# A change to a kernel

A Trainium2 kernel in Tile for eight cores. Each change is traced through the code before it is run; then its result is given, and at the end why.

## The inputs

From the reference program:

~~~python
kernel_name = 'mk_adaln_d1_jaxref_r8_0d9c51'
~~~

The reference program's inputs, by name, type and shape, before any split over the cores:

~~~text
L0_attn_x: bfloat16 [2, 1024, 256]
L0_attn_Wq: bfloat16 [256, 256]
L0_attn_bq: bfloat16 [256]
L0_attn_Wk: bfloat16 [256, 256]
L0_attn_bk: bfloat16 [256]
L0_attn_Wv: bfloat16 [256, 256]
L0_attn_bv: bfloat16 [256]
L0_attn_Wo: bfloat16 [256, 256]
L0_attn_bo: bfloat16 [256]
L0_ffn_gate_w: bfloat16 [32, 256]
L0_ffn_w1: bfloat16 [32, 256, 176]
L0_ffn_w2: bfloat16 [32, 176, 256]
L0_ffn_w3: bfloat16 [32, 256, 176]
L0_ffn_sw1: bfloat16 [256, 352]
L0_ffn_sw2: bfloat16 [352, 256]
L0_ffn_sw3: bfloat16 [256, 352]
L0_c: bfloat16 [2, 256]
L0_wmod: bfloat16 [256, 1536]
~~~

## The kernel

This version passes the check below. Parts that the changes do not touch are left out, as marked.

~~~python
import numpy as np
import concourse.bass as bass
import concourse.tile as tile
from concourse import mybir
import ml_dtypes
BF = mybir.dt.bfloat16
F32 = mybir.dt.float32
ACTF = mybir.ActivationFunctionType
ALU = mybir.AluOpType
AX = mybir.AxisListType
GROUPS = [list(range(8))]
NE = 32
NI = 176
CAP = 256.0
TINY = float(np.finfo(np.float32).tiny)
def input_shard_spec():
    ax = ("core_a", "core_b", "hbm")
    return {
        "L0_attn_x": (None, ax, None),
        "L0_attn_Wq": (None, ax),
        "L0_attn_Wk": (None, ax),
        "L0_attn_Wv": (None, ax),
        "L0_attn_bq": (ax,),
        "L0_attn_bk": (ax,),
        "L0_ffn_w1": (ax, None, None),
        "L0_ffn_w3": (ax, None, None),
    }
# ... lines 28 to 57 left out
    ident = np.eye(128, dtype=np.float32)
    neg = -30000.0
    mkk = np.tril(np.full((128, 128), neg, np.float32), -1)
# ... lines 61 to 69 left out
def kernel(tc, ins, outs):
# ... lines 71 to 80 left out
    with ExitStack() as st:
        sb = st.enter_context(tc.sbuf_pool(name="sb", bufs=1))
        wk = st.enter_context(tc.sbuf_pool(name="wk", bufs=2))
        ps = st.enter_context(tc.psum_pool(name="ps", bufs=1))
        BANK = 2048
        def scores_tile(name):
            return ps.tile([128, 1024], F32, name=name, tag="S", bufs=2, offset=0)
        def hidden_tile(name):
            return ps.tile([128, 1024], F32, name=name, tag="hh", bufs=3, offset=0)
        def bank(name, tag, k, bufs=1, dt=F32):
            return ps.tile([128, 512 if dt == F32 else 1024], dt, name=name, tag=tag, bufs=bufs, offset=k * BANK)
        def coll(dst, src, **kw):
            with tc.collective(replica_groups=GROUPS, shared_outs=[dst], sems=1) as cc:
                (r,) = cc.sems
                inc = cc.remote_dma_broadcast_einops(dst, src, remote_sem=r, **kw)
                cc.wait_inc(r, inc, acquire=[dst])
        wz = sb.tile([128, 512], BF, name="wz")
        nc.vector.memset(wz[:], 0.0)
        xo = sb.tile([128, 2, 256], BF, name="xo")
        nc.sync.dma_start(out=xo[:], in_=x.rearrange("b p d -> p b d"))
        c2 = sb.tile([2, 256], BF, name="c2")
        nc.scalar.dma_start(out=c2[:], in_=ins["L0_c"][:, :])
        mats = sb.tile([128, 6, 128], BF, name="mats")
        nc.sync.dma_start(out=mats[:], in_=mats_d[:, :, :])
        ident, mkk, ones, tri, sel, mkq = [mats[:, i, :] for i in range(6)]
        wmod = sb.tile([128, 2, 1536], BF, name="wmod")
        wmsrc = ins["L0_wmod"].rearrange("(j p) m -> p j m", p=128)
        nc.sync.dma_start(out=wmod[:, :, 0:512], in_=wmsrc[:, :, 0:512])
        auxl = sb.tile([128, 128], BF, name="auxl")
        nc.vector.memset(auxl[:], 0.0)
        brow = sb.tile([1, 2, 32], BF, name="brow")
        wqkv = sb.tile([128, 3, 2, 32], BF, name="wqkv")
# ... lines 113 to 116 left out
        w13m = sb.tile([128, 2, 4, 2, NI], BF, name="w13m")
        w13src = [ins["L0_ffn_" + n].rearrange("e (p j) i -> p e j i", j=2) for n in ["w1", "w3"]]
        pid = nc.sync.partition_id()
        auxr = sb.tile([128, 1024], BF, name="auxr")
        nc.vector.memset(auxr[:], 0.0)
        nc.sync.dma_start(out=auxr[0:7, :], in_=auxr_d[bass.ds(pid, 1), :, :].rearrange("g p t -> p (g t)"))
        wo = sb.tile([128, 2, 256], BF, name="wo")
        bvc = sb.tile([128, 2], BF, name="bvc")
        bor = sb.tile([1, 256], BF, name="bor")
        gw = sb.tile([32, 256], BF, name="gw")
        cwt = sb.tile([128, 2, 16], F32, name="cwt")
        negi = sb.tile([128, 32], F32, name="negi")
        def load_small(_):
            return [
                nc.sync.dma_start(out=w13m[:, 1], in_=w13src[1]),
                nc.sync.dma_start(out=wmod[:, :, 512:1536], in_=wmsrc[:, :, 512:1536]),
                nc.sync.dma_start(out=wo[:], in_=ins["L0_attn_Wo"].rearrange("(j p) m -> p j m", p=128)),
                nc.sync.dma_start(out=bvc[:], in_=ins["L0_attn_bv"].rearrange("(j p) -> p j", p=128)),
                nc.sync.dma_start(out=bor[:], in_=ins["L0_attn_bo"].rearrange("(o m) -> o m", o=1)),
                nc.sync.dma_start(out=gw[:], in_=ins["L0_ffn_gate_w"][:, :]),
                nc.sync.dma_start(out=cwt[:], in_=cw_d[bass.ds(pid, 1), :, :, :].rearrange("g p a k -> p (g a) k")),
                nc.sync.dma_start(out=negi[:], in_=negi_d[:, :]),
            ]
        w13 = [sb.tile([128, 4, 8, 352], BF, name="w13q%d" % q) for q in range(2)]
        w13o = [sb.tile([128, 4, 352], BF, name="w13o%d" % q) for q in range(2)]
        w2s = sb.tile([128, 47, 256], BF, name="w2s")
        sw13 = sb.tile([128, 2, 2, 352], BF, name="sw13")
        w2flat = ins["L0_ffn_w2"].rearrange("e i d -> (e i) d").rearrange("(p c) d -> p c d", c=44)
        def load_shared(_):
            return [nc.sync.dma_start(out=sw13[:, wi], in_=ins["L0_ffn_" + n].rearrange("(p j) i -> p j i", j=2))
                    for wi, n in enumerate(["sw1", "sw3"])] + [
                nc.sync.dma_start(out=w2s[:, 44:46, :], in_=ins["L0_ffn_sw2"][0:256, :].rearrange("(c p) d -> p c d", p=128)),
                nc.sync.dma_start(out=w2s[0:96, 46, :], in_=ins["L0_ffn_sw2"][256:352, :])]
        def load_w2(q):
            c = slice(0, 11) if q == 0 else slice(11, 44)
            return [nc.sync.dma_start(out=w2s[:, c, :], in_=w2flat[:, c, :])]
        def own_w13(q, wi, copy):
            for j in range(2):
                copy(out=w13o[q][:, 2 * wi + j, :].rearrange("p (e k c) -> p e k c", e=4, k=4),
                     in_=w13m[:, wi, :, j, :].rearrange("p e (k c) -> p e k c", k=4)[:, :, :, 22 * q:22 * q + 22])
        def send_w13(q, wi, n=1):
            coll(w13[q][:, 2 * wi:2 * wi + 2 * n], w13o[q][:, 2 * wi:2 * wi + 2 * n], repeat="R p a f -> S p a R f")
        mrk = sb.tile([1, 8], BF, name="mrk")
        def gated(slot, src, loads):
            m = nc.gpsimd.tensor_copy(out=mrk[:, slot:slot + 1], in_=src)
            for fn, i in loads:
                for d in fn(i):
                    tc.add_manual_dep(d.ins, m.ins.name, mybir.DependencyInfo(mybir.DependencyClass.Sync, mybir.DependencyReason.DATA), reason="weights behind the exchange")
        done = {}
        heap = []
        def start(t, gen):
            heap.append([t, len(heap), gen])
        def run():
            waiting = []
            now = 0.0
            while heap or waiting:
# ... lines 173 to 180 left out
                if isinstance(r, str):
                    if r in done:
                        heap.append([now, i, gen])
                    else:
                        waiting.append((r, i, gen))
                elif r is not None:
                    heap.append([now + r, i, gen])
                for w in [w for w in waiting if w[0] in done]:
                    waiting.remove(w)
                    heap.append([now, w[1], w[2]])
        def half(name, dt=F32, late=False):
            t = bank(name, "ml", 7) if late else bank(name, "m", 5, 3)
            return t[:] if dt == F32 else t[:].bitcast(dt)
        st.enter_context(tc.manual_schedule())
        junk = sb.tile([1, 8], F32, name="junk")
        nc.vector.memset(junk[:], 0.0)
        nc.scalar.activation(junk[:], junk[:], ACTF.Tanh)
        mhalf = sb.tile([128, 8], F32, name="mhalf")
        nc.vector.memset(mhalf[:], -0.5)
        wqp = sb.tile([128, 2, 128], BF, name="wqp")
        nc.vector.memset(wqp[:], 0.0)
        vau, kz = [], []
        for b in range(2):
            v = sb.tile([128, 8, 2, 17], BF, name="vau%d" % b)
            nc.vector.memset(v[:], 1.0)
            vau.append(v)
            kz.append(sb.tile([128, 2, 1024], BF, name="kz%d" % b))
        nc.gpsimd.memset(kz[0][:], 0.0)
        th = sb.tile([2, 256], F32, name="th")
        nc.scalar.dma_start(out=auxl[0:7, :], in_=auxl_d[:, :])
        nc.scalar.activation(th[:], c2[:], ACTF.Tanh, scale=0.5)
        nc.scalar.dma_start(out=w13m[:, 0], in_=w13src[0])
        sc = sb.tile([2, 256], BF, name="sc")
        def rstd(dst, var):
            nc.vector.tensor_scalar_add(out=dst, in0=var, scalar1=1e-5)
            nc.gpsimd.tensor_tensor(out=dst, in0=dst, in1=mhalf[:, 0:dst.shape[1]], op=ALU.pow)
        def warm(n):
            pw = half("pw")
            for i in range(n):
                nc.tensor.matmul(pw, lhsT=wz[:, 0:128], rhs=wz[:], start=True, stop=True)
        stt = sb.tile([128, 2, 6], F32, name="stt")
        mv = sb.tile([128, 2, 2], F32, name="mv")
        rs = sb.tile([128, 2], F32, name="rs")
# ... lines 224 to 227 left out
        rstd(rs[:], mv[:, :, 1])
        nc.gpsimd.memset(kz[1][:], 0.0)
        nc.vector.scalar_tensor_tensor(out=th[:], in0=th[:], scalar=1.0, in1=c2[:], op0=ALU.add, op1=ALU.mult)
        nc.vector.tensor_scalar_mul(out=sc[:], in0=th[:], scalar1=0.5)
        warm(7)
        ptp = half("ptp", BF)
        for j in range(2):
            nc.tensor.transpose(ptp[:, 4 * j:4 * j + 2], sc[:, j * 128:(j + 1) * 128], ident[0:2, 0:2])
        scT = sb.tile([128, 2, 2], BF, name="scT")
        nc.vector.tensor_copy(out=scT[:], in_=ptp[:, 0:8].rearrange("p (j k) -> p j k", j=2)[:, :, 0:2])
        xn = sb.tile([128, 2, 256], BF, name="xn")
        for b in range(2):
            nc.vector.tensor_scalar(out=xn[:, b, :], in0=xo[:, b, :], scalar1=mv[:, b, 0:1], scalar2=rs[:, b:b + 1], op0=ALU.subtract, op1=ALU.mult)
        pm1 = half("pm1")
        for k in range(4):
            for j in range(2):
                nc.tensor.matmul(pm1[:, 2 * k:2 * k + 2], lhsT=wmod[:, j, k * 128:(k + 1) * 128], rhs=scT[:, j, :], start=j == 0, stop=j == 1)
        sac = sb.tile([128, 2, 2], F32, name="sac")
        cac = sb.tile([128, 2, 2], F32, name="cac")
        pm1v = pm1[:, 0:8].rearrange("p (k j r) -> p k j r", k=2, j=2)
        nc.vector.tensor_copy(out=sac[:], in_=pm1v[:, 0])
        nc.vector.tensor_scalar_add(out=cac[:], in0=pm1v[:, 1], scalar1=1.0)
        scB = sb.tile([128, 2, 2, 128], BF, name="scB")
        for j in range(2):
            nc.gpsimd.tensor_copy(out=scB[:, j], in_=scT[:, j, :].unsqueeze(2).to_broadcast([128, 2, 128]))
        hTall = []
        for b in range(2):
            pt = half("pt", BF)
            hTo = sb.tile([128, 2, 128], BF, name="hTo%d" % b)
            for j in range(2):
                nc.tensor.transpose(pt[:, j * 128:(j + 1) * 128], xn[:, b, j * 128:(j + 1) * 128], ident)
            for j in range(2):
                if b == 0:
                    nc.vector.tensor_scalar(out=hTo[:, j, :], in0=pt[:, j * 128:(j + 1) * 128], scalar1=cac[:, j, b:b + 1], scalar2=sac[:, j, b:b + 1], op0=ALU.mult, op1=ALU.add)
                else:
                    nc.scalar.activation(hTo[:, j, :], pt[:, j * 128:(j + 1) * 128], ACTF.Identity, scale=cac[:, j, b:b + 1], bias=sac[:, j, b:b + 1])
            ha = sb.tile([128, 8, 256], BF, name="hTall%d" % b)
            hTall.append((ha, hTo))
        def gather_h(b):
            ha, hTo = hTall[b]
            coll(ha[:], hTo[:].rearrange("p j t -> p (j t)"), repeat="R p f -> S p R f")
# ... lines 269 to 279 left out
        auxt = sb.tile([128, 1024], BF, name="auxt")
        for hf in range(2):
            cs = slice(hf * 512, hf * 512 + 512)
            paux = scores_tile("paux")
            nc.tensor.matmul(paux[:, 0:512], lhsT=auxl[:, :], rhs=auxr[:, cs], start=True, stop=True)
            nc.scalar.copy(auxt[:, cs], paux[:, 0:512])
        gab = sb.tile([128, 2, 2, 256], F32, name="gab")
        sbc = sb.tile([128, 2, 2], F32, name="sbc")
        cbc = sb.tile([128, 2, 2], F32, name="cbc")
        gT = sb.tile([128, 2, 32], BF, name="gT")
        bvf = sb.tile([128, 2], F32, name="bvf")
        gs = sb.tile([128, 2, 256], F32, name="gs")
        g2 = sb.tile([128, 2, 256], F32, name="g2")
        def gains(gi, off):
            pg = half("pg", late=gi == 1)
            for b in range(2):
                for j in range(2):
                    nc.tensor.matmul(pg[:, b * 256:(b + 1) * 256], lhsT=scB[:, j, b], rhs=wmod[:, j, off:off + 256], start=j == 0, stop=j == 1)
            pgv = pg.rearrange("p (b d) -> p b d", b=2)
            if gi == 0:
                nc.vector.tensor_scalar_mul(out=g2[:], in0=pgv, scalar1=2.0)
                yield 1.0
            else:
                nc.scalar.activation(g2[:], pgv, ACTF.Copy, scale=2.0)
                yield "h2T1"
                yield 0.4
            nc.vector.tensor_scalar(out=gs[:], in0=g2[:], scalar1=0.0, scalar2=-0.5, op0=ALU.is_ge, op1=ALU.add)
            yield 1.0 + 0.6 * gi
            nc.vector.scalar_tensor_tensor(out=g2[:], in0=g2[:], scalar=-1.0, in1=g2[:], op0=ALU.mult, op1=ALU.max)
            yield 1.0 + 0.6 * gi
            nc.vector.scalar_tensor_tensor(out=gab[:, gi], in0=g2[:], scalar=0.5, in1=gs[:], op0=ALU.max, op1=ALU.mult)
            done["gains%d" % gi] = 1
        def mod2():
            yield from gains(0, 512)
        def mod2b():
            pm2 = half("pm2")
            for k, off in enumerate([768, 1024]):
                for jd in range(2):
                    for j in range(2):
                        nc.tensor.matmul(pm2[:, (2 * k + jd) * 2:(2 * k + jd) * 2 + 2],
                                         lhsT=wmod[:, j, off:off + 256].rearrange("p (q j) -> p j q", j=2)[:, jd, :],
                                         rhs=scT[:, j, :], start=j == 0, stop=j == 1)
            pm2v = pm2[:, 0:8].rearrange("p (k j r) -> p k j r", k=2, j=2)
            nc.vector.tensor_copy(out=sbc[:], in_=pm2v[:, 0])
            nc.vector.tensor_scalar_add(out=cbc[:], in0=pm2v[:, 1], scalar1=1.0)
            yield 0.8
            pgt = half("pgt", BF)
            for j in range(2):
                nc.tensor.transpose(pgt[:, j * 32:(j + 1) * 32], gw[:, :].rearrange("e (q j) -> e j q", j=2)[:, j, :], ident[0:32, 0:32])
            nc.vector.tensor_copy(out=gT[:], in_=pgt[:, 0:64].rearrange("p (j e) -> p j e", j=2))
            yield 0.8
            nc.vector.tensor_copy(out=bvf[:], in_=bvc[:])
            done["mod2"] = 1
        def mod3():
            yield "exp1"
            yield 0.05
            yield from gains(1, 1280)
        ENG = [mybir.EngineType.PE, mybir.EngineType.Activation, mybir.EngineType.DVE]
        qT = [sb.tile([128, 1024], BF, name="qk%d" % b) for b in range(2)]
        kT = kz
        sq = [sb.tile([128, 1024], BF, name="sq%d" % b) for b in range(2)]
        oks = [sb.tile([1, 1], mybir.dt.int32, name="ok%d" % b) for b in range(2)]
        def qkv(b):
            ha = hTall[b][0]
            pqks = []
            for hf in range(2):
                cs = slice(hf * 512, hf * 512 + 512)
                pqk = half("pqk")
                if b == 0:
                    nc.tensor.matmul(pqk, lhsT=auxl[:, :], rhs=auxr[:, cs], start=True, stop=False)
                for j in range(2):
                    nc.tensor.matmul(pqk.rearrange("p (r t) -> p r t", r=4), lhsT=wqp[:, j, :],
                                     rhs=ha[:, 4 * hf:4 * hf + 4, j * 128:(j + 1) * 128], start=b == 1 and j == 0, stop=j == 1)
                if b == 0:
                    nc.vector.tensor_copy(out=qT[b][:, cs], in_=pqk)
                    nc.scalar.copy(kT[b][0:32, 0, cs], pqk[64:96, :])
                    pqks.append(pqk)
                else:
                    nc.vector.tensor_tensor(out=qT[b][:, cs], in0=pqk, in1=auxt[:, cs], op=ALU.add)
                yield 0.7
            if b == 0:
                for hf in range(2):
                    cs = slice(hf * 512, hf * 512 + 512)
                    nc.vector.tensor_copy(out=kT[b][32:64, 1, cs], in_=pqks[hf][96:128, :])
            else:
                for h in range(2):
                    nc.gpsimd.tensor_copy(out=kT[b][32 * h:32 * h + 32, h, :], in_=qT[b][64 + 32 * h:96 + 32 * h, :])
            pv = half("pv")
            for t in range(8):
                for j in range(2):
                    nc.tensor.matmul(pv[:, t * 32:(t + 1) * 32], lhsT=ha[:, t, j * 128:(j + 1) * 128], rhs=wqkv[:, 2, j], start=j == 0, stop=j == 1)
            nc.vector.tensor_copy(out=vau[b][:, :, :, 0:16], in_=pv[:, 0:256].rearrange("p (t h r) -> p t h r", t=8, h=2))
            done["qkv%d" % b] = 1
        def scores_ok(b):
            yield "qkv%d" % b
            nc.vector.tensor_tensor(out=sq[b][:], in0=qT[b][:], in1=qT[b][:], op=ALU.mult)
            yield 1.2
            pn = half("pn")
            for t in range(8):
                nc.tensor.matmul(pn[:, t * 4:t * 4 + 4], lhsT=sq[b][:, t * 128:(t + 1) * 128], rhs=sel[:, 0:4], start=True, stop=True)
            mx = sb.tile([128, 2], BF, name="mx%d" % b)
            nc.vector.tensor_reduce(out=mx[:], in_=pn[:, 0:32].rearrange("p (t w h) -> p w t h", w=2, h=2), axis=AX.XY, op=ALU.max)
            yield 1.2
            for w in range(2):
                nc.tensor.matmul(pn[0:1, 128 + w * 128:256 + w * 128], lhsT=mx[:, w:w + 1], rhs=ident, start=True, stop=True)
            m1 = sb.tile([1, 2], F32, name="m1%d" % b)
            nc.vector.tensor_reduce(out=m1[:], in_=pn[0:1, 128:384].rearrange("p (w t) -> p w t", w=2), axis=AX.X, op=ALU.max)
            nc.vector.scalar_tensor_tensor(out=m1[:, 0:1], in0=m1[:, 0:1], scalar=1.0, in1=m1[:, 1:2], op0=ALU.mult, op1=ALU.mult)
            nc.vector.tensor_scalar(out=oks[b][:], in0=m1[:, 0:1], scalar1=57600.0, scalar2=None, op0=ALU.is_le)
            done["ok%d" % b] = 1
        def true_max(b, sp):
            mcol = wk.tile([128, 8, 128], BF, name="mcol", bufs=1)
            nc.vector.memset(mcol[:], 0.0)
            for h in range(2):
                for qi in range(8):
                    n = (qi + 1) * 128
                    mf = wk.tile([128, 2], F32, name="mf")
                    for c0 in range(0, n, 512):
                        w = min(512, n - c0)
                        nc.tensor.matmul(sp[:, 0:w], lhsT=qT[b][:, qi * 128:(qi + 1) * 128], rhs=kT[b][:, h, c0:c0 + w], start=True, stop=True)
                        if c0 + w == n:
                            nc.vector.tensor_tensor(out=sp[:, w - 128:w], in0=sp[:, w - 128:w], in1=mkq, op=ALU.add)
                        nc.vector.tensor_reduce(out=mf[:, c0 // 512:c0 // 512 + 1], in_=sp[:, 0:w], axis=AX.X, op=ALU.max)
                    if n > 512:
                        nc.vector.tensor_tensor(out=mf[:, 0:1], in0=mf[:, 0:1], in1=mf[:, 1:2], op=ALU.max)
                    c = 32 * h + 20
                    nc.vector.tensor_copy(out=mcol[:, qi, c:c + 1], in_=mf[:, 0:1])
                    nc.vector.tensor_tensor(out=mcol[:, qi, c + 1:c + 2], in0=mf[:, 0:1], in1=mcol[:, qi, c:c + 1], op=ALU.subtract)
            for hf in range(2):
                for t in range(4):
                    nc.tensor.matmul(sp[:, t * 128:(t + 1) * 128], lhsT=mcol[:, 4 * hf + t, :], rhs=ident, start=True, stop=True)
                hs = slice(hf * 512, hf * 512 + 512)
                nc.vector.tensor_tensor(out=qT[b][:, hs], in0=qT[b][:, hs], in1=sp[:, 0:512], op=ALU.subtract)
        def attend_true_max(b, ctx, pcs):
            sp = half("tm")
            true_max(b, sp)
            cx = wk.tile([64, 1024], BF, name="cx", bufs=1)
            nc.vector.memset(cx[:], 0.0)
            for c in range(2):
                for h in range(2):
                    for ki in range(4 * c + 4):
# ... lines 421 to 426 left out
                        p = wk.tile([128, 1024], BF, name="pTs", tag="pT%d" % (7 + ki % 2), bufs=1)
# ... lines 428 to 434 left out
            for h in range(2):
                rlf = wk.tile([128, 8], F32, name="rlf")
# ... lines 437 to 439 left out
        ctxs = [sb.tile([128, 8, 32], BF, name="ctx%d" % b) for b in range(2)]
        COMBOS = [[(0, 0)], [(0, 1), (0, 7)], [(0, 2), (0, 6)], [(0, 3), (0, 5)], [(0, 4), (1, 4)],
                  [(1, 0)], [(1, 1), (1, 7)], [(1, 2), (1, 6)], [(1, 3), (1, 5)]]
        VALUES = [[(0, 0)], [(0, 1), (0, 7)], [(0, 2), (0, 6)], [(0, 3), (0, 5)], [(0, 4)],
                  [(1, 0), (1, 4)], [(1, 1), (1, 7)], [(1, 2), (1, 6)], [(1, 3), (1, 5)]]
        def attend(b):
            q, ctx = qT[b], ctxs[b]
            yield "qkv%d" % b
            if b:
                yield "exp0"
                yield "ok1"
                okr = nc.values_load(oks[1][0:1, 0:1], engines=[mybir.EngineType.PE, mybir.EngineType.DVE])
                with tc.If(okr < 1):
                    true_max(1, half("tm"))
            pT = {}
            pcv = []
            def scores(ci):
                sp = scores_tile("sp")
                off = 0
                for h, ki in COMBOS[ci]:
                    n = 1024 - ki * 128
                    c0 = 0
                    while c0 < n:
                        w = min(n - c0, 512 - (off + c0) % 512)
                        first = c0 == 0
                        nc.tensor.matmul(sp[:, off + c0:off + c0 + w], lhsT=kT[b][:, h, ki * 128:(ki + 1) * 128],
                                         rhs=q[:, ki * 128 + c0:ki * 128 + c0 + w], start=True, stop=not first)
                        if first:
                            nc.tensor.matmul(sp[:, off:off + 128], lhsT=ident, rhs=mkk, start=False, stop=True)
                        c0 += w
                    off += n
                p = wk.tile([128, 1024], BF, name="pT%d" % ci, tag="pT%d" % ci, bufs=1)
                nc.scalar.activation(p[:, 0:off], sp[:, 0:off], ACTF.Exp, scale=0.25)
                off = 0
                for h, ki in COMBOS[ci]:
                    pT[(h, ki)] = p[:, off:off + 1024 - ki * 128]
                    off += 1024 - ki * 128
            left = [[ki + 1 for ki in range(8)] for _ in range(2)]
            def values(h, ki):
                for qi in range(ki, 8):
                    left[h][qi] -= 1
                    nc.tensor.matmul(pcv[h][:, qi, :], lhsT=pT[(h, ki)][:, (qi - ki) * 128:(qi - ki + 1) * 128],
                                     rhs=vau[b][:, ki, h, :], start=False, stop=not any(map(sum, left)))
            for ci in range(9):
                scores(ci)
                yield 0.95
                if ci == 2:
                    if b:
                        yield "ctx0"
                    pctx = bank("pctx", "pctx", 4)
                    pcv += [pctx[:, 136 * h:136 * h + 136].rearrange("p (t r) -> p t r", t=8) for h in range(2)]
                    nc.tensor.matmul(pctx[:, 0:272], lhsT=wz[:, 0:128], rhs=wz[:, 0:272], start=True, stop=False)
                if ci > 1:
                    for h, ki in VALUES[ci - 2]:
                        values(h, ki)
            done["exp%d" % b] = 1
            for ci in (7, 8):
                yield 0.1 if b else 0.95
                for h, ki in VALUES[ci]:
                    values(h, ki)
            pv4 = pctx[:, 0:272].rearrange("p (h t r) -> p t h r", h=2, t=8)
            rl = wk.tile([128, 8, 2], F32, name="rl")
            nc.vector.reciprocal(out=rl[:], in_=pv4[:, :, :, 16])
# ... lines 503 to 511 left out
        x1 = sb.tile([128, 2, 256], F32, name="x1")
        h2T = [sb.tile([128, 2, 128], BF, name="h2T%d" % b) for b in range(2)]
        wg = [sb.tile([128, 32], F32, name="wg%d" % b) for b in range(2)]
        wrep = [sb.tile([128, 128], BF, name="wrep%d" % b) for b in range(2)]
        cna = [sb.tile([128, 8, 32], BF, name="cna%d" % b) for b in range(2)]
        def mid(b):
            yield "ctx%d" % b
            cr = sb.tile([128, 8, 32], BF, name="cr%d" % b)
            coll(cr[:], ctxs[b][:], rearrange="R p S f -> S p R f")
            if b == 0:
                send_w13(1, 0, 2)
            else:
                done["cr1"] = 1
            yield 1.6 + 1.8 * b
            cT = sb.tile([128, 256], BF, name="cT%d" % b)
            pct = half("pct", BF, late=b == 1)
            for j in range(2):
                nc.tensor.transpose(pct[:, j * 128:(j + 1) * 128], cr[:, 4 * j:4 * j + 4, :].rearrange("p r f -> p (r f)"), ident)
            yield "mod2"
            for j in range(2):
                nc.vector.tensor_scalar_add(out=cT[:, j * 128:(j + 1) * 128], in0=pct[:, j * 128:(j + 1) * 128], scalar1=bvf[:, j:j + 1])
            yield 0.7 + 1.9 * b
            po = half("po", late=b == 1)
            nc.tensor.matmul(po[:, 0:256], lhsT=ones[0:1, :], rhs=bor[:, :], start=True, stop=False)
            for j in range(2):
                nc.tensor.matmul(po[:, 0:256], lhsT=cT[:, j * 128:(j + 1) * 128], rhs=wo[:, j, :], start=False, stop=j == 1)
            xx = x1[:, b, :]
            nc.vector.tensor_tensor(out=xx, in0=po[:, 0:256], in1=gab[:, 0, b, :], op=ALU.mult)
            nc.vector.tensor_tensor(out=xx, in0=xx, in1=xo[:, b, :], op=ALU.add)
            stt = sb.tile([128, 6], F32, name="sttb%d" % b)
            mv = sb.tile([128, 2], F32, name="mvb%d" % b)
            rs = sb.tile([128, 1], F32, name="rsb%d" % b)
# ... lines 544 to 548 left out
            xn2 = sb.tile([128, 2, 128], BF, name="xn2%d" % b)
            nc.vector.tensor_scalar(out=xn2[:].rearrange("p j q -> p q j"), in0=xx, scalar1=mv[:, 0:1], scalar2=rs[:], op0=ALU.subtract, op1=ALU.mult)
            yield 1.3 + 0.3 * b
            pt2 = half("pt2", BF, late=b == 1)
            for j in range(2):
                nc.tensor.transpose(pt2[:, j * 128:(j + 1) * 128], xn2[:, j, :], ident)
            for j in range(2):
                nc.vector.tensor_scalar(out=h2T[b][:, j, :], in0=pt2[:, j * 128:(j + 1) * 128],
                                        scalar1=cbc[:, j, b:b + 1], scalar2=sbc[:, j, b:b + 1], op0=ALU.mult, op1=ALU.add)
            done["h2T%d" % b] = 1
            yield 0.9 + 0.8 * b
            plg = half("plg", late=b == 1)
            for j in range(2):
                nc.tensor.matmul(plg[:, 0:32], lhsT=h2T[b][:, j, :], rhs=gT[:, j, :], start=j == 0, stop=j == 1)
            ew = sb.tile([128, 32], F32, name="ew%d" % b)
            mk = sb.tile([128, 32], BF, name="mk%d" % b)
            m8 = sb.tile([128, 8], F32, name="m8%d" % b)
            nm = sb.tile([128, 1], F32, name="nm%d" % b)
            ssum = sb.tile([128, 1], F32, name="ssum%d" % b)
            key = sb.tile([128, 32], F32, name="key%d" % b)
            nc.vector.tensor_reduce(out=nm[:], in_=plg[:, 0:32], axis=AX.X, op=ALU.max, negate=True)
            nc.scalar.activation(ew[:], plg[:, 0:32], ACTF.Exp, bias=nm[:], accum_out=ssum[:])
            done["ew%d" % b] = 1
# ... lines 572 to 576 left out
            nc.vector.max(out=m8[:], in_=key[:])
            nc.vector.tensor_scalar(out=mk[:], in0=key[:], scalar1=m8[:, 5:6], scalar2=None, op0=ALU.is_ge)
            yield 1.6
            pcn = half("pcn", late=b == 1)
            nc.tensor.matmul(pcn[:, 0:32], lhsT=ones, rhs=mk[:], start=True, stop=True)
            nc.tensor.matmul(pcn[:, 32:64], lhsT=tri, rhs=mk[:], start=True, stop=True)
            cnt = sb.tile([128, 32], BF, name="cnt%d" % b)
            bas = sb.tile([128, 32], F32, name="bas%d" % b)
            bas2 = sb.tile([128, 32], F32, name="basl%d" % b)
            nc.vector.tensor_copy(out=cnt[:], in_=pcn[:, 0:32])
            nc.vector.tensor_copy(out=bas2[:], in_=pcn[:, 32:64])
            coll(cna[b][:], cnt[:], repeat="R p f -> S p R f")
            done["cna%d" % b] = 1
            nc.vector.tensor_tensor(out=wg[b][:], in0=ew[:], in1=mk[:], op=ALU.mult)
            yield 1.3 + 0.3 * b
            tmpc = sb.tile([128, 32, 8 + 8 * b], F32, name="tmpc%d" % b)
# ... lines 593 to 599 left out
            wgb = sb.tile([128, 32, 4], BF, name="wgb%d" % b)
            nc.vector.scalar_tensor_tensor(out=wgb[:], in0=bas[:].unsqueeze(2).to_broadcast([128, 32, 4]), scalar=CAP, in1=wg[b][:].unsqueeze(2).to_broadcast([128, 32, 4]), op0=ALU.is_lt, op1=ALU.mult)
            yield 1.0 - 0.4 * b
            pwr = half("pwr", late=True)
            nc.tensor.matmul(pwr[:, 0:128], lhsT=wgb[:].rearrange("p e k -> p (e k)"), rhs=ident, start=True, stop=True)
            nc.vector.tensor_copy(out=wrep[b][:], in_=pwr[:, 0:128])
            done["wg%d" % b] = 1
        every = sb.tile([128, 2, 8, 256], BF, name="every")
        def experts(b):
            yield "h2T%d" % b
            yield "moe0" if b else "ctx1"
            if b == 0:
                yield "ew0"
            slots, hid = {}, {}
            st8 = {"n": 0}
            def lhs(wi, j, c):
                if c >= 44:
                    w = min(128, 352 - (c - 44) * 128)
                    return sw13[:, wi, j, (c - 44) * 128:(c - 44) * 128 + w], w
                return w13[c // 22][:, 2 * wi + j].rearrange("p r f -> p (r f)")[:, c % 22:2816:22], 128
            def chunks(g):
                return [44, 45, 46] if g == 0 else list(range(4 * g - 4, 4 * g))
            def l1(g):
                hh = hidden_tile("hh")
                for wi in range(2):
                    for i, c in enumerate(chunks(g)):
                        for j in range(2):
                            lw, w = lhs(wi, j, c)
                            nc.tensor.matmul(hh[0:w, wi * 512 + i * 128:wi * 512 + (i + 1) * 128], lhsT=lw, rhs=h2T[b][:, j, :], start=j == 0, stop=j == 1)
                sl = wk.tile([128, 512], BF, name="silu", bufs=3)
                if g == 0:
                    nc.scalar.activation(sl[:, 0:256], hh[:, 0:256], ACTF.Silu)
                    nc.scalar.activation(sl[0:96, 256:384], hh[0:96, 256:384], ACTF.Silu)
                else:
                    nc.scalar.activation(sl[:], hh[:, 0:512], ACTF.Silu)
                slots[g] = (hh, sl)
            def gate(g):
                hh, sl = slots.pop(g)
                hw = wk.tile([128, 512], BF, name="hw", bufs=12)
                hid[g] = hw
                if g == 0:
                    nc.vector.tensor_tensor(out=hw[:, 0:256], in0=hh[:, 512:768], in1=sl[:, 0:256], op=ALU.mult)
                    nc.vector.tensor_tensor(out=hw[0:96, 256:384], in0=hh[0:96, 768:896], in1=sl[0:96, 256:384], op=ALU.mult)
                else:
                    nc.vector.tensor_tensor(out=hw[:], in0=hh[:, 512:1024], in1=sl[:], op=ALU.mult)
            def route(g):
                hv = hid[g][:].rearrange("p (c t) -> p c t", c=4)
                eng = nc.vector if b else nc.gpsimd
                eng.tensor_tensor(out=hv, in0=hv, in1=wrep[b][:].unsqueeze(1).to_broadcast([128, 4, 128]), op=ALU.mult)
            def l2(g):
                hw = hid.pop(g)
                for i, c in enumerate(chunks(g)):
                    w = 96 if c == 46 else 128
                    nc.tensor.matmul(y[:, 0:256], lhsT=hw[0:w, i * 128:(i + 1) * 128], rhs=w2s[0:w, c, :], start=st8["n"] == 0, stop=st8["n"] == 46)
                    st8["n"] += 1
            LAG = 4 if b else 5
            y = None
            known = False
            routed = 1
            for n in range(12 + LAG):
                if n < 12:
                    l1(n)
                if n >= LAG and not known:
                    yield "wg%d" % b
                    known = True
                if 0 < n < 13:
                    gate(n - 1)
# ... lines 667 to 671 left out
                if n > LAG:
                    if y is None:
                        yield "y0" if b else "ctx1"
                        y = bank("y", "y", 6)
                    l2(n - LAG - 1)
                if n == 11:
                    done["moe%d" % b] = 1
                yield 1.58 if LAG < n < 12 else 1.1 if n < 12 else 0.35
            l2(11)
            assert st8["n"] == 47
            yield "gains1"
            yo = wk.tile([128, 256], F32, name="yo")
            ob = wk.tile([128, 256], BF, name="ob")
# ... lines 685 to 688 left out
            ov = out[b].rearrange("(r p) d -> p r d", p=128)
            nc.sync.dma_start(out=ov[:, 0:4], in_=every[:, b, 0:4, :])
            (nc.scalar if b else nc.sync).dma_start(out=ov[:, 4:8], in_=every[:, b, 4:8, :])
        def w_first():
            yield "qkv0"
            for wi in range(2):
                own_w13(0, wi, nc.vector.tensor_copy)
            send_w13(0, 0, 2)
            gated(0, hTall[1][0][0:1, 0, 0:1], [(load_shared, 0), (load_w2, 0)])
            yield 7.0
            for wi in range(2):
                own_w13(1, wi, nc.gpsimd.tensor_copy)
            yield "cna0"
            gated(2, cna[0][0:1, 0, 0:1], [(load_w2, 1)])
        start(18.4, qkv(0))
        start(20.6, attend(0))
        start(18.0, w_first())
        start(22.4, scores_ok(0))
        start(23.8, qkv(1))
        start(22.4, scores_ok(1))
        start(25.0, attend(1))
        start(21.7, mod2())
        start(22.2, mod2b())
        start(33.5, mod3())
        start(28.0, mid(0))
        start(30.0, mid(1))
# ... lines 715 to 718 left out
~~~

## The check

Each version is built for the chip and then run in the instruction-level simulator with its race detector on. The run must end, and the outputs must be finite and agree with the reference within bounds. A version can fail by a data race, a semaphore race, a deadlock, NaN or inf, wrong values, a read of memory that it has not written, or a refusal by the build. The simulator fills memory that was never written with NaN and refuses most reads of bytes that still belong to an earlier tile. Tile gives a tile its slot at its first write; tiles of one tag take their slots in the order in which the code first writes them, while other ready work may be reordered; a deadlock over slots is found when the kernel is built.

## Change 1, to the kernel above

~~~diff
--- before.py
+++ after.py
@@ -83,10 +83,8 @@
         wk = st.enter_context(tc.sbuf_pool(name="wk", bufs=2))
         ps = st.enter_context(tc.psum_pool(name="ps", bufs=1))
         BANK = 2048
-        def scores_tile(name):
-            return ps.tile([128, 1024], F32, name=name, tag="S", bufs=2, offset=0)
-        def hidden_tile(name):
-            return ps.tile([128, 1024], F32, name=name, tag="hh", bufs=3, offset=0)
+        def big(name):
+            return ps.tile([128, 1024], F32, name=name, tag="S", bufs=3, offset=0)
         def bank(name, tag, k, bufs=1, dt=F32):
             return ps.tile([128, 512 if dt == F32 else 1024], dt, name=name, tag=tag, bufs=bufs, offset=k * BANK)
         def coll(dst, src, **kw):
@@ -142,14 +140,16 @@
         w2s = sb.tile([128, 47, 256], BF, name="w2s")
         sw13 = sb.tile([128, 2, 2, 352], BF, name="sw13")
         w2flat = ins["L0_ffn_w2"].rearrange("e i d -> (e i) d").rearrange("(p c) d -> p c d", c=44)
-        def load_shared(_):
+        def load_sw13(_):
             return [nc.sync.dma_start(out=sw13[:, wi], in_=ins["L0_ffn_" + n].rearrange("(p j) i -> p j i", j=2))
-                    for wi, n in enumerate(["sw1", "sw3"])] + [
+                    for wi, n in enumerate(["sw1", "sw3"])]
+        def load_sw2(_):
+            return [
                 nc.sync.dma_start(out=w2s[:, 44:46, :], in_=ins["L0_ffn_sw2"][0:256, :].rearrange("(c p) d -> p c d", p=128)),
                 nc.sync.dma_start(out=w2s[0:96, 46, :], in_=ins["L0_ffn_sw2"][256:352, :])]
         def load_w2(q):
-            c = slice(0, 11) if q == 0 else slice(11, 44)
-            return [nc.sync.dma_start(out=w2s[:, c, :], in_=w2flat[:, c, :])]
+            cs = [(0, 12)] if q == 0 else [(12, 28), (28, 44)]
+            return [nc.sync.dma_start(out=w2s[:, c0:c1, :], in_=w2flat[:, c0:c1, :]) for c0, c1 in cs]
         def own_w13(q, wi, copy):
             for j in range(2):
                 copy(out=w13o[q][:, 2 * wi + j, :].rearrange("p (e k c) -> p e k c", e=4, k=4),
@@ -188,9 +188,12 @@
                 for w in [w for w in waiting if w[0] in done]:
                     waiting.remove(w)
                     heap.append([now, w[1], w[2]])
-        def half(name, dt=F32, late=False):
-            t = bank(name, "ml", 7) if late else bank(name, "m", 5, 3)
+        def half(name, dt=F32):
+            t = bank(name, "m", 7)
             return t[:] if dt == F32 else t[:].bitcast(dt)
+        def front(name, dt=F32):
+            t = big(name)
+            return t[:, 0:512] if dt == F32 else t[:, 0:512].bitcast(dt)
         st.enter_context(tc.manual_schedule())
         junk = sb.tile([1, 8], F32, name="junk")
         nc.vector.memset(junk[:], 0.0)
@@ -215,7 +218,7 @@
             nc.vector.tensor_scalar_add(out=dst, in0=var, scalar1=1e-5)
             nc.gpsimd.tensor_tensor(out=dst, in0=dst, in1=mhalf[:, 0:dst.shape[1]], op=ALU.pow)
         def warm(n):
-            pw = half("pw")
+            pw = front("pw")
             for i in range(n):
                 nc.tensor.matmul(pw, lhsT=wz[:, 0:128], rhs=wz[:], start=True, stop=True)
         stt = sb.tile([128, 2, 6], F32, name="stt")
@@ -230,7 +233,7 @@
         nc.vector.scalar_tensor_tensor(out=th[:], in0=th[:], scalar=1.0, in1=c2[:], op0=ALU.add, op1=ALU.mult)
         nc.vector.tensor_scalar_mul(out=sc[:], in0=th[:], scalar1=0.5)
         warm(7)
-        ptp = half("ptp", BF)
+        ptp = front("ptp", BF)
         for j in range(2):
             nc.tensor.transpose(ptp[:, 4 * j:4 * j + 2], sc[:, j * 128:(j + 1) * 128], ident[0:2, 0:2])
         scT = sb.tile([128, 2, 2], BF, name="scT")
@@ -238,7 +241,7 @@
         xn = sb.tile([128, 2, 256], BF, name="xn")
         for b in range(2):
             nc.vector.tensor_scalar(out=xn[:, b, :], in0=xo[:, b, :], scalar1=mv[:, b, 0:1], scalar2=rs[:, b:b + 1], op0=ALU.subtract, op1=ALU.mult)
-        pm1 = half("pm1")
+        pm1 = front("pm1")
         for k in range(4):
             for j in range(2):
                 nc.tensor.matmul(pm1[:, 2 * k:2 * k + 2], lhsT=wmod[:, j, k * 128:(k + 1) * 128], rhs=scT[:, j, :], start=j == 0, stop=j == 1)
@@ -252,7 +255,7 @@
             nc.gpsimd.tensor_copy(out=scB[:, j], in_=scT[:, j, :].unsqueeze(2).to_broadcast([128, 2, 128]))
         hTall = []
         for b in range(2):
-            pt = half("pt", BF)
+            pt = front("pt", BF)
             hTo = sb.tile([128, 2, 128], BF, name="hTo%d" % b)
             for j in range(2):
                 nc.tensor.transpose(pt[:, j * 128:(j + 1) * 128], xn[:, b, j * 128:(j + 1) * 128], ident)
@@ -280,7 +283,7 @@
         auxt = sb.tile([128, 1024], BF, name="auxt")
         for hf in range(2):
             cs = slice(hf * 512, hf * 512 + 512)
-            paux = scores_tile("paux")
+            paux = big("paux")
             nc.tensor.matmul(paux[:, 0:512], lhsT=auxl[:, :], rhs=auxr[:, cs], start=True, stop=True)
             nc.scalar.copy(auxt[:, cs], paux[:, 0:512])
         gab = sb.tile([128, 2, 2, 256], F32, name="gab")
@@ -291,7 +294,7 @@
         gs = sb.tile([128, 2, 256], F32, name="gs")
         g2 = sb.tile([128, 2, 256], F32, name="g2")
         def gains(gi, off):
-            pg = half("pg", late=gi == 1)
+            pg = half("pg")
             for b in range(2):
                 for j in range(2):
                     nc.tensor.matmul(pg[:, b * 256:(b + 1) * 256], lhsT=scB[:, j, b], rhs=wmod[:, j, off:off + 256], start=j == 0, stop=j == 1)
@@ -344,7 +347,7 @@
             pqks = []
             for hf in range(2):
                 cs = slice(hf * 512, hf * 512 + 512)
-                pqk = half("pqk")
+                pqk = half("pqk") if b else front("pqk") if hf == 0 else bank("pqk", "pctx", 6)[:]
                 if b == 0:
                     nc.tensor.matmul(pqk, lhsT=auxl[:, :], rhs=auxr[:, cs], start=True, stop=False)
                 for j in range(2):
@@ -442,36 +445,36 @@
                   [(1, 0)], [(1, 1), (1, 7)], [(1, 2), (1, 6)], [(1, 3), (1, 5)]]
         VALUES = [[(0, 0)], [(0, 1), (0, 7)], [(0, 2), (0, 6)], [(0, 3), (0, 5)], [(0, 4)],
                   [(1, 0), (1, 4)], [(1, 1), (1, 7)], [(1, 2), (1, 6)], [(1, 3), (1, 5)]]
+        zero_reg = nc.gpsimd.to_reg(0.0)
         def attend(b):
             q, ctx = qT[b], ctxs[b]
             yield "qkv%d" % b
             if b:
-                yield "exp0"
                 yield "ok1"
                 okr = nc.values_load(oks[1][0:1, 0:1], engines=[mybir.EngineType.PE, mybir.EngineType.DVE])
                 with tc.If(okr < 1):
                     true_max(1, half("tm"))
+                yield "exp0"
             pT = {}
             pcv = []
             def scores(ci):
-                sp = scores_tile("sp")
+                sp = big("sp")
                 off = 0
                 for h, ki in COMBOS[ci]:
                     n = 1024 - ki * 128
                     c0 = 0
                     while c0 < n:
                         w = min(n - c0, 512 - (off + c0) % 512)
-                        first = c0 == 0
                         nc.tensor.matmul(sp[:, off + c0:off + c0 + w], lhsT=kT[b][:, h, ki * 128:(ki + 1) * 128],
-                                         rhs=q[:, ki * 128 + c0:ki * 128 + c0 + w], start=True, stop=not first)
-                        if first:
-                            nc.tensor.matmul(sp[:, off:off + 128], lhsT=ident, rhs=mkk, start=False, stop=True)
+                                         rhs=q[:, ki * 128 + c0:ki * 128 + c0 + w], start=True, stop=True)
                         c0 += w
                     off += n
                 p = wk.tile([128, 1024], BF, name="pT%d" % ci, tag="pT%d" % ci, bufs=1)
                 nc.scalar.activation(p[:, 0:off], sp[:, 0:off], ACTF.Exp, scale=0.25)
                 off = 0
                 for h, ki in COMBOS[ci]:
+                    nc.gpsimd.affine_select(out=p[:, off:off + 128], in_=p[:, off:off + 128], pattern=[[1, 128]], compare_op=ALU.is_ge,
+                                            fill=zero_reg, base=0, channel_multiplier=-1)
                     pT[(h, ki)] = p[:, off:off + 1024 - ki * 128]
                     off += 1024 - ki * 128
             left = [[ki + 1 for ki in range(8)] for _ in range(2)]
@@ -482,19 +485,19 @@
                                      rhs=vau[b][:, ki, h, :], start=False, stop=not any(map(sum, left)))
             for ci in range(9):
                 scores(ci)
-                yield 0.95
-                if ci == 2:
+                yield 0.92
+                if ci == 3:
                     if b:
                         yield "ctx0"
-                    pctx = bank("pctx", "pctx", 4)
+                    pctx = bank("pctx", "pctx", 6)
                     pcv += [pctx[:, 136 * h:136 * h + 136].rearrange("p (t r) -> p t r", t=8) for h in range(2)]
                     nc.tensor.matmul(pctx[:, 0:272], lhsT=wz[:, 0:128], rhs=wz[:, 0:272], start=True, stop=False)
-                if ci > 1:
-                    for h, ki in VALUES[ci - 2]:
+                if ci > 2:
+                    for h, ki in VALUES[ci - 3]:
                         values(h, ki)
             done["exp%d" % b] = 1
-            for ci in (7, 8):
-                yield 0.1 if b else 0.95
+            for ci in (6, 7, 8):
+                yield 0.1 if b else 0.9
                 for h, ki in VALUES[ci]:
                     values(h, ki)
             pv4 = pctx[:, 0:272].rearrange("p (h t r) -> p t h r", h=2, t=8)
@@ -519,19 +522,21 @@
             cr = sb.tile([128, 8, 32], BF, name="cr%d" % b)
             coll(cr[:], ctxs[b][:], rearrange="R p S f -> S p R f")
             if b == 0:
+                gated(0, hTall[1][0][0:1, 0, 0:1], [(load_sw13, 0)])
                 send_w13(1, 0, 2)
+                gated(1, hTall[1][0][0:1, 0, 0:1], [(load_sw2, 0), (load_w2, 0)])
             else:
                 done["cr1"] = 1
             yield 1.6 + 1.8 * b
             cT = sb.tile([128, 256], BF, name="cT%d" % b)
-            pct = half("pct", BF, late=b == 1)
+            pct = half("pct", BF)
             for j in range(2):
                 nc.tensor.transpose(pct[:, j * 128:(j + 1) * 128], cr[:, 4 * j:4 * j + 4, :].rearrange("p r f -> p (r f)"), ident)
             yield "mod2"
             for j in range(2):
                 nc.vector.tensor_scalar_add(out=cT[:, j * 128:(j + 1) * 128], in0=pct[:, j * 128:(j + 1) * 128], scalar1=bvf[:, j:j + 1])
             yield 0.7 + 1.9 * b
-            po = half("po", late=b == 1)
+            po = half("po")
             nc.tensor.matmul(po[:, 0:256], lhsT=ones[0:1, :], rhs=bor[:, :], start=True, stop=False)
             for j in range(2):
                 nc.tensor.matmul(po[:, 0:256], lhsT=cT[:, j * 128:(j + 1) * 128], rhs=wo[:, j, :], start=False, stop=j == 1)
@@ -549,7 +554,7 @@
             xn2 = sb.tile([128, 2, 128], BF, name="xn2%d" % b)
             nc.vector.tensor_scalar(out=xn2[:].rearrange("p j q -> p q j"), in0=xx, scalar1=mv[:, 0:1], scalar2=rs[:], op0=ALU.subtract, op1=ALU.mult)
             yield 1.3 + 0.3 * b
-            pt2 = half("pt2", BF, late=b == 1)
+            pt2 = half("pt2", BF)
             for j in range(2):
                 nc.tensor.transpose(pt2[:, j * 128:(j + 1) * 128], xn2[:, j, :], ident)
             for j in range(2):
@@ -557,7 +562,7 @@
                                         scalar1=cbc[:, j, b:b + 1], scalar2=sbc[:, j, b:b + 1], op0=ALU.mult, op1=ALU.add)
             done["h2T%d" % b] = 1
             yield 0.9 + 0.8 * b
-            plg = half("plg", late=b == 1)
+            plg = half("plg")
             for j in range(2):
                 nc.tensor.matmul(plg[:, 0:32], lhsT=h2T[b][:, j, :], rhs=gT[:, j, :], start=j == 0, stop=j == 1)
             ew = sb.tile([128, 32], F32, name="ew%d" % b)
@@ -577,7 +582,7 @@
             nc.vector.max(out=m8[:], in_=key[:])
             nc.vector.tensor_scalar(out=mk[:], in0=key[:], scalar1=m8[:, 5:6], scalar2=None, op0=ALU.is_ge)
             yield 1.6
-            pcn = half("pcn", late=b == 1)
+            pcn = half("pcn")
             nc.tensor.matmul(pcn[:, 0:32], lhsT=ones, rhs=mk[:], start=True, stop=True)
             nc.tensor.matmul(pcn[:, 32:64], lhsT=tri, rhs=mk[:], start=True, stop=True)
             cnt = sb.tile([128, 32], BF, name="cnt%d" % b)
@@ -600,16 +605,15 @@
             wgb = sb.tile([128, 32, 4], BF, name="wgb%d" % b)
             nc.vector.scalar_tensor_tensor(out=wgb[:], in0=bas[:].unsqueeze(2).to_broadcast([128, 32, 4]), scalar=CAP, in1=wg[b][:].unsqueeze(2).to_broadcast([128, 32, 4]), op0=ALU.is_lt, op1=ALU.mult)
             yield 1.0 - 0.4 * b
-            pwr = half("pwr", late=True)
+            pwr = half("pwr")
             nc.tensor.matmul(pwr[:, 0:128], lhsT=wgb[:].rearrange("p e k -> p (e k)"), rhs=ident, start=True, stop=True)
             nc.vector.tensor_copy(out=wrep[b][:], in_=pwr[:, 0:128])
             done["wg%d" % b] = 1
         every = sb.tile([128, 2, 8, 256], BF, name="every")
         def experts(b):
             yield "h2T%d" % b
-            yield "moe0" if b else "ctx1"
-            if b == 0:
-                yield "ew0"
+            yield "moe0" if b else "ew0"
+            yield "exp1"
             slots, hid = {}, {}
             st8 = {"n": 0}
             def lhs(wi, j, c):
@@ -620,7 +624,7 @@
             def chunks(g):
                 return [44, 45, 46] if g == 0 else list(range(4 * g - 4, 4 * g))
             def l1(g):
-                hh = hidden_tile("hh")
+                hh = big("hh")
                 for wi in range(2):
                     for i, c in enumerate(chunks(g)):
                         for j in range(2):
@@ -644,7 +648,7 @@
                     nc.vector.tensor_tensor(out=hw[:], in0=hh[:, 512:1024], in1=sl[:], op=ALU.mult)
             def route(g):
                 hv = hid[g][:].rearrange("p (c t) -> p c t", c=4)
-                eng = nc.vector if b else nc.gpsimd
+                eng = nc.gpsimd if b == 0 and g % 2 else nc.vector
                 eng.tensor_tensor(out=hv, in0=hv, in1=wrep[b][:].unsqueeze(1).to_broadcast([128, 4, 128]), op=ALU.mult)
             def l2(g):
                 hw = hid.pop(g)
@@ -652,7 +656,7 @@
                     w = 96 if c == 46 else 128
                     nc.tensor.matmul(y[:, 0:256], lhsT=hw[0:w, i * 128:(i + 1) * 128], rhs=w2s[0:w, c, :], start=st8["n"] == 0, stop=st8["n"] == 46)
                     st8["n"] += 1
-            LAG = 4 if b else 5
+            LAG = 6 if b else 8
             y = None
             known = False
             routed = 1
@@ -672,11 +676,11 @@
                 if n > LAG:
                     if y is None:
                         yield "y0" if b else "ctx1"
-                        y = bank("y", "y", 6)
+                        y = bank("y", "pctx", 6)
                     l2(n - LAG - 1)
                 if n == 11:
                     done["moe%d" % b] = 1
-                yield 1.58 if LAG < n < 12 else 1.1 if n < 12 else 0.35
+                yield 1.58 if LAG < n < 12 else 1.1 if n < 12 else 0.6
             l2(11)
             assert st8["n"] == 47
             yield "gains1"
@@ -694,7 +698,6 @@
             for wi in range(2):
                 own_w13(0, wi, nc.vector.tensor_copy)
             send_w13(0, 0, 2)
-            gated(0, hTall[1][0][0:1, 0, 0:1], [(load_shared, 0), (load_w2, 0)])
             yield 7.0
             for wi in range(2):
                 own_w13(1, wi, nc.gpsimd.tensor_copy)
@@ -704,11 +707,11 @@
         start(20.6, attend(0))
         start(18.0, w_first())
         start(22.4, scores_ok(0))
-        start(23.8, qkv(1))
+        start(23.0, qkv(1))
         start(22.4, scores_ok(1))
         start(25.0, attend(1))
-        start(21.7, mod2())
-        start(22.2, mod2b())
+        start(29.5, mod2())
+        start(28.6, mod2b())
         start(33.5, mod3())
         start(28.0, mid(0))
         start(30.0, mid(1))
~~~

### Trace

1. The hunks, in order.
   - `scores_tile` and `hidden_tile` become `big`: tag "S", bufs=3, 4 KiB each, banks 0-5.
   - `load_shared` splits into `load_sw13` and `load_sw2`. `load_w2` is cut at 12 and 28.
   - `half` has one slot, tag "m", bank 7. `front` is the first bank of an S tile.
   - `warm`, `ptp`, `pm1` and `pt` move to `front`; `paux` moves to `big`; `pg` loses `late`.
   - `pqk` for b=0 goes to `front`, then to tag "pctx", bank 6.
   - `attend` loses the mask matmul and gains Pool `affine_select` with `zero_reg`. `exp0` is waited after the `If`. `pctx` moves to bank 6 and values lag by three.
   - `mid(0)` gets two `gated` calls, and every `late` goes.
   - `experts` waits "exp1", shares "S", has new LAGs, alternates `route` engines, and puts `y` on tag "pctx".
   - `w_first` loses one `gated`. Start times move.

2. PSUM space. S is 3 x 4096 B = 12288 B, banks 0-5. "pctx" is bank 6 and "m" is bank 7. That is 8 x 2 KiB = 16 KiB per partition, with no overlap between tags. Each matmul output is at most 512 fp32 in one bank. This closes.

3. Mask direction. `mkk = np.tril(..., -1)` put -30000 where key row k > query column q. The new `pattern=[[1, 128]]`, `base=0`, `channel_multiplier=-1`, `is_ge` keeps q - k >= 0 and fills 0 elsewhere. For COMBOS[1], key block 1 has its diagonal at p[0:128] and block 7 at p[896:1024]. For COMBOS[4], the offsets are 0 and 512. Each select covers exactly the diagonal block. The operands are SBUF, which Pool may access, and the fill is a Pool register.

4. Could the unmasked exponent give inf? `oks` tests the product of squared norms against 57600, so |q||k| <= 240 over the rows that `sel` sums and their share of the exponent is at most 60. exp(60) is finite in bf16. Above the bound a masked entry could be large, but the select replaces it rather than multiplying. The exp write, the select and the value matmul name the same `p`, so Tile orders them. Closed.

5. Scores flags. Each piece is now `start=True, stop=True`. COMBOS[1] writes 0:512, 512:896 and 896:1024. The third clears the written-bits of its bank, not the data, as the Trainium skill's PSUM page states, and nothing accumulates there later. Closed.

6. Values lag. ci=3 opens `pctx` by a zero matmul over 272 columns. ci=3..8 runs VALUES[0..5], and the tail runs 6, 7, 8. VALUES[5] needs (1,0) and (1,4), made at COMBOS[5] and COMBOS[4]. All nine run once.

7. Tag "pctx" order: `pqk` (hf=1), pctx0, pctx1, y0, y1. `pqk` is last read in `qkv(0)` before "qkv0". pctx1 is behind "ctx0", y0 behind "ctx1", y1 behind "y0". The lines that set these flags are partly left out. The waits agree with the tag order.

8. Tag "S". The hf=0 `pqk` lives from 18.4 to 19.8, and `attend(0)` cannot take S before "qkv0". `experts` waits "exp1", so all scores tiles come first. At the change of batch, hh(11) of b=0 may be live with two of b=1. After `gate(0)` frees one, the next finds a slot, so three suffice.

9. Tag "m", one slot. Is any tile held across a yield while another generator takes one? `pn` is. `scores_ok(0)` starts at 22.4 with "qkv0" set at about 19.8, writes `pn` at 23.6, yields 1.2, and writes it again at 24.8. `qkv(1)` runs at 23.0, 23.7 and 24.4. So `pqk` for hf=1 is written in code at 23.7 while `pn` is still needed.

10. Is that a cycle? `pqk` (hf=1) needs the slot of `pn`. The remaining work on `pn` reads `mx`, `ident` and `pn` only, none of which needs `pqk`, `qT[1]` or `pv`. If ready work may pass a blocked first write, as the check says, the second `pn` matmuls and the m1 reduce run, the slot is freed and `pqk` follows. If `tc.manual_schedule()` pinned the TensorE order to code order, TensorE would wait on itself. The printed lines do not say what that context pins, and part of `run` is left out. There is no data cycle, so this is possible, not certain.

11. Other "m" holders. `pn` of b=1 runs from about 25.6 to 26.8, with no other "m" user in that time. `tm` comes after "ok1", so after that `pn`. `pm2` (28.6), `pgt` (29.4) and `pg` (29.5) are each read before the next yield. `pct` in `mid(0)` waits "mod2", set near 30.2. "ctx0" cannot come before 20.6 + 9 x 0.92 + 3 x 0.9 = 31.6, so the wait returns at once. `po`, `pt2`, `pcn` and `pwr` are read at once. `plg` is followed by lines left out.

12. Moved `If`. `true_max(1, ...)` now runs while `attend(0)` is open. It writes bank 7, `mcol`, `mf` and `qT[1]`. Until its `attend_true_max`, `attend(0)` uses `qT[0]` and banks 0-6. Its instructions are all on PE and DVE, the engines of `values_load`. Closed.

13. "pT" tags, bufs=1. `attend(1)` writes pT6 long after its wait for "ctx0" at ci=3, which follows the b=0 values 6, 7, 8. The ones before it were read in the main loop.

14. Weights. `sw13` is loaded in `mid(0)` before "h2T0", which `experts(0)` waits on. `w2s` 0:12 and 44:47 are loaded there too, and 12:44 after "cna0", before "wg0" and the first `l2`. The slices join without a gap. `w13o[1]` is made near 26.8, and `send_w13(1, 0, 2)` comes after 31.6.

15. `hw`, bufs=12. With LAG 8, eight or nine are live in b=0. At the overlap: b=0 holds 3..10 (8), b=1 adds one (9), `gate(11)` makes 10, then `l2` frees one every 0.6 against one new per 1.1. It never passes 12. 11 + LAG + 1 trips leave `l2(11)` for the end: 3 + 11 x 4 = 47. Closed.

16. `route` on odd g for b=0 goes to Pool, with SBUF operands only. The DVE inputs of `route` start at partition 0. The `front` bitcast turns 512 fp32 into 1024 bf16, as `pt` needs.

17. Weighing. Mask, flags, lags and tag orders agree. The riskiest point is `pn` against `pqk` in the single "m" slot. It closes because the rest of `pn` depends on nothing from `pqk`, provided ready work may pass a blocked first write. The forecast is a pass, with a slot deadlock at build as the main alternative.

Verdict before the run: it passes the check (chance of passing: 62 in 100).

### Result

The version deadlocked.

~~~text
concourse.bass_interp.DeadlockException: Deadlock detected!
Tile pqk_367 (needed by I-368, InstMatmult from kernel.py::354) is waiting for a slot of tag 'm' of pool 'ps' (bufs=1); all of that tag's slots are held by pn_356.
If the tiles on a line above must be live at the same time, raise bufs= for their tag or give some of them another tag.
If tiles on the same bytes must be live at the same time, give one of them other bytes, for example with offset= or a larger ring window.
Core 0, ins I-369, InstMatmult from kernel.py::354 deadlocked waiting for instruction I-368, InstMatmult from kernel.py::354 to start in instruction I-369
Core 0, ins I-370, InstTensorTensor from kernel.py::361 deadlocked waiting for instruction I-369, InstMatmult from kernel.py::354 to complete in instruction I-370
Core 0, ins I-372, InstMatmult from kernel.py::494 deadlocked waiting for instruction I-369, InstMatmult from kernel.py::354 to start in instruction I-372
Core 0, ins I-373, InstMatmult from kernel.py::484 deadlocked waiting for instruction I-372, InstMatmult from kernel.py::494 to start in instruction I-373
Core 0, ins I-374, InstMatmult from kernel.py::484 deadlocked waiting for instruction I-373, InstMatmult from kernel.py::484 to start in instruction I-374
Core 0, ins I-374, InstMatmult from kernel.py::484 deadlocked waiting for instruction I-372, InstMatmult from kernel.py::494 to start in instruction I-374
Core 0, ins I-375, InstMatmult from kernel.py::484 deadlocked waiting for instruction I-374, InstMatmult from kernel.py::484 to start in instruction I-375
Core 0, ins I-376, InstMatmult from kernel.py::484 deadlocked waiting for instruction I-372, InstMatmult from kernels/ti
~~~

## Trying a fix

Steps 9 and 10 found this: `pqk_367` is the hf=1 tile of `qkv(1)`, `pn_356` that of `scores_ok(0)`, on tag 'm' with bufs=1. TensorE kept code order. A repair must issue all work on `pn` within one turn of its generator; later start times would only move the overlap.

~~~diff
--- before.py
+++ after.py
@@ -383,5 +383,4 @@
             mx = sb.tile([128, 2], BF, name="mx%d" % b)
             nc.vector.tensor_reduce(out=mx[:], in_=pn[:, 0:32].rearrange("p (t w h) -> p w t h", w=2, h=2), axis=AX.XY, op=ALU.max)
-            yield 1.2
             for w in range(2):
                 nc.tensor.matmul(pn[0:1, 128 + w * 128:256 + w * 128], lhsT=mx[:, w:w + 1], rhs=ident, start=True, stop=True)
~~~

Without the second yield, both matmul groups and both reduces on `pn` come before any later 'm' tile in code order, for b=0 and b=1 alike, and no space is added. "ok0" and "ok1" are set 1.2 earlier, so the moved `If` is placed sooner, still after `oks[1]` is written. The main risk is a left-out line that reads `plg`, or holds another `half` tile, across a yield. A pass is likelier than not. Chance of passing: 68 in 100.

The patched version produced NaN or inf.

~~~text
concourse.bass_interp.WorkerFailure: Worker process crashed during simulation: 1 (exit code 1)
Worker 1 raised bass_rust.NonfiniteError: dt.float32@sp_321_set:[[1024, 128], [1, 1024]]_acted has 4 nonfinite elements, 0.0030517578125%
~~~

### A second try, on top of the first

The slot deadlock is gone; a second fault that it hid now shows. The message counts 4 nonfinite elements in the `acted` result of `sp_321`, whose Exp covers all 1024 columns; 4 of 131072 is the printed percentage. The low number makes it likely COMBOS[0] of b=0. Change 1 dropped the `mkk` matmul, so entries with key > query reach Exp unmasked, and `affine_select` replaces them only afterwards. Step 4 trusted `oks`, which does not bound the masked entries: its norms sum only the rows of `sel`, while the scores also take the `slopes` term, which is positive where key > query. For b=1, `true_max` subtracts a maximum taken with `mkq` added, which does not bound the masked entries either. The mask should act before Exp. Pool cannot reach PSUM, so `affine_select` cannot do it there; the accumulating `mkk` matmul can, and with it the select is redundant.

~~~diff
--- before.py
+++ after.py
@@ -445,5 +445,4 @@
         VALUES = [[(0, 0)], [(0, 1), (0, 7)], [(0, 2), (0, 6)], [(0, 3), (0, 5)], [(0, 4)],
                   [(1, 0), (1, 4)], [(1, 1), (1, 7)], [(1, 2), (1, 6)], [(1, 3), (1, 5)]]
-        zero_reg = nc.gpsimd.to_reg(0.0)
         def attend(b):
             q, ctx = qT[b], ctxs[b]
@@ -466,5 +465,7 @@
                         w = min(n - c0, 512 - (off + c0) % 512)
                         nc.tensor.matmul(sp[:, off + c0:off + c0 + w], lhsT=kT[b][:, h, ki * 128:(ki + 1) * 128],
-                                         rhs=q[:, ki * 128 + c0:ki * 128 + c0 + w], start=True, stop=True)
+                                         rhs=q[:, ki * 128 + c0:ki * 128 + c0 + w], start=True, stop=c0 > 0)
+                        if c0 == 0:
+                            nc.tensor.matmul(sp[:, off:off + 128], lhsT=ident, rhs=mkk, start=False, stop=True)
                         c0 += w
                     off += n
@@ -473,6 +474,4 @@
                 off = 0
                 for h, ki in COMBOS[ci]:
-                    nc.gpsimd.affine_select(out=p[:, off:off + 128], in_=p[:, off:off + 128], pattern=[[1, 128]], compare_op=ALU.is_ge,
-                                            fill=zero_reg, base=0, channel_multiplier=-1)
                     pT[(h, ki)] = p[:, off:off + 1024 - ki * 128]
                     off += 1024 - ki * 128
~~~

Each diagonal block gets -30000 before Exp, right after its first piece and before another `start=True` in that bank, as in the passing kernel. First pieces are always at least 128 columns wide, so the written-bits are set under the mask. Exp then gives 0 there. No space or tile is added. The remaining risk is a later fault, such as an 'm' tile held in left-out lines, though the build accepted or had not yet reached those. A pass is likely. Chance of passing: 77 in 100.

The patched version passed the check.

The last run confirms the two patches together; the patched version was not run on a chip. They cure both faults for the check. They give up the second yield within `scores_ok` and the Pool mask of change 1, whose place the earlier mask matmul takes again. Removing `affine_select` and restoring the matmul were not tested apart. Two corrections: "must" in the first try is too strict, since later start times, or a wait of `qkv(1)` for "ok0" before its tiles, could also put all work on this `pn` ahead of `pqk` in code order, though neither was run; and "had not yet reached" is false, since slot deadlocks are found at build and the second run was simulating.

## Why change 1 failed

TensorE instructions start in code order here. The first message shows it, and `st.enter_context(tc.manual_schedule())` is the printed sign of it. A tile that TensorE must write again therefore may not wait behind another tile's first write on its only slot. Before the change `bank(name, "m", 5, 3)` gave three slots.

The second fault has its own rule: the result of an `nc.scalar.activation` must be finite when it is written, because the check stops at an inf there even where a later instruction would replace it. Before the change the `mkk` matmul lowered the masked scores ahead of Exp. The second run does not show that the outputs would have been wrong, since `affine_select` puts 0 in those places before `values` reads them.

On a chip. The build stops while the instructions are being ordered, so no program exists and nothing reaches a chip.

On a chip. The build stops while the instructions are being ordered, so no program exists and nothing reaches a chip.

The trace in hindsight. Step 10 went wrong. It asked whether the remaining `pn` work needs data from `pqk`, and let that work pass a blocked first write on the same engine. It raised the alternative, that `tc.manual_schedule()` pins TensorE to code order, and rated it only possible. Hand-chosen times such as `start(23.0, qkv(1))` and `yield 1.2` would serve little purpose if instructions were freely reordered. Step 17 gave the same assumption as its closing reason.

Step 4 went wrong as well, and the build's stop hid it until the second run. It took `oks` as a bound on the exponent, though its norms sum only the rows of `sel` and the scores also take the `slopes` term, which is positive where key > query. It then closed the case above the bound by the later replacement, without asking whether Exp itself could give inf, which the check refuses. The times in step 9 hold, and the first patched version no longer deadlocked.

To carry over. When a change cuts the slots of a tag under `tc.manual_schedule()`, list each tile of that tag that is still written or read after a yield, and look for first writes of the tag by other generators in between that find no free slot. If the later use stands in code order behind such a write on the same engine, or behind work that waits for it, code order completes the cycle without a data dependence. When a mask moves behind an Exp, bound the unmasked inputs too, or keep the mask in front.
